# A change to a kernel

A Trainium2 kernel in Tile. Each change is traced through the code before it is run; then its result is given, and at the end why.

## The inputs

From the reference program:

~~~python
kernel_name = 'mk_conv_seq_d2_conv_nhwc256_c2f12c'
~~~

The reference program's inputs, by name, type and shape:

~~~text
x: float32 [4, 64, 64, 256]
L0_conv_Wf: float32 [256, 32]
L0_conv_bf: float32 [32]
L0_conv_Wg: float32 [256, 32]
L0_conv_bg: float32 [32]
L0_conv_Wh: float32 [256, 128]
L0_conv_bh: float32 [128]
L0_conv_Wo: float32 [128, 256]
L0_conv_bo: float32 [256]
L1_conv_Wq: float32 [256, 256]
L1_conv_Wk: float32 [256, 256]
L1_conv_Wv1: float32 [256, 256]
L1_conv_Wv2: float32 [256, 256]
L1_conv_Wo: float32 [256, 256]
L1_conv_ln_agg_g: float32 [256]
L1_conv_ln_agg_b: float32 [256]
L1_conv_W1: float32 [256, 512]
L1_conv_b1: float32 [512]
L1_conv_W2: float32 [512, 256]
L1_conv_b2: float32 [256]
L1_conv_ln_out_g: float32 [256]
L1_conv_ln_out_b: float32 [256]
~~~

## The kernel

This version passes the check below. Parts that the changes do not touch are left out, as marked.

~~~python
import math
from contextlib import ExitStack
import concourse.bass as bass
import concourse.tile as tile
from concourse import mybir
from concourse.bass import ts
from concourse.masks import make_identity
from concourse._compat import with_exitstack
F32 = mybir.dt.float32
BF16 = mybir.dt.bfloat16
AF = mybir.ActivationFunctionType
ALU = mybir.AluOpType
AX = mybir.AxisListType
P = 128
C = 256
CQK = 32
T = 4096
N = 64
D = 32
NPAIR = 4
IG = 8
NIG = N // IG
QB = 512
NQB = T // QB
NP = T // 256
NKC = T // P
LN_EPS = 1e-5
@with_exitstack
def attention_then_triangle_kernel(
    ctx: ExitStack,
    tc: tile.TileContext,
    x, Wf, bf, Wg, bg, Wh, bh, Wo0, bo,
    Wq, Wk, Wv1, Wv2, Wo1, lag, lab, W1, b1, W2, b2, log_, lob,
    out,
):
    nc = tc.nc
    NB = x.shape[0]
    xf = x.rearrange("b h w c -> b (h w) c")
    outf = out.rearrange("b h w c -> b (h w) c")
    const = ctx.enter_context(tc.tile_pool(name="const", bufs=1))
    big = ctx.enter_context(tc.tile_pool(name="big", bufs=1))
    work = ctx.enter_context(tc.tile_pool(name="work", bufs=2))
    small = ctx.enter_context(tc.tile_pool(name="small", bufs=3))
    dram = ctx.enter_context(tc.tile_pool(name="dram", bufs=2, space=bass.MemoryType.DRAM))
    psA = ctx.enter_context(tc.tile_pool(name="psA", bufs=2, space=bass.MemoryType.PSUM))
    psB = ctx.enter_context(tc.tile_pool(name="psB", bufs=2, space=bass.MemoryType.PSUM))
    psC = ctx.enter_context(tc.tile_pool(name="psC", bufs=2, space=bass.MemoryType.PSUM))
    def pa(name):
        return psA.tile([P, 2, 512], F32, tag="a", name=name)
    def pb(name):
        return psB.tile([P, 512], F32, tag="b", name=name)
    def pc(name):
        return psC.tile([P, 512], F32, tag="c", name=name)
    def ctile(shape, name):
        return const.tile(shape, F32, tag=name, name=name)
    scale1 = 1.0 / math.sqrt(D)
    nc.scalar.preload_act_table_set("natural_log_exp_and_others")
    ident = ctile([P, P], "ident")
    make_identity(nc, ident)
    ones_b = const.tile([P, P], BF16, tag="ones", name="ones")
    nc.gpsimd.memset(ones_b, 1.0)
    ones_f = ctile([P, P], "ones_f")
# ... lines 63 to 82 stand in the diff
    wv2_sb = wload(Wv2, "wv2", 2, C)
    w1_sb = wload(W1, "w1", 2, 2 * C)
# ... lines 85 to 105 stand in the diff
    wo1_sb = ctile([P, 2, C], "wo1")
    def load_wo1():
        src = Wo1.rearrange("(q h c d) n -> q d c h n", q=NPAIR, h=2, c=4)
        for pair in range(NPAIR):
# ... lines 110 to 180 stand in the diff
            nc.vector.tensor_reduce(m, mx, AX.X, ALU.max)
            ps = pb("row")
            for n in range(4):
                nc.tensor.matmul(
                    ps[:, ts(n, P)], m[:, n : n + 1].to_broadcast([P, P]), ident, start=True, stop=True
                )
            row = work.tile([P, QB], BF16, tag="attP", name="row")
            nc.scalar.mul(row, ps, -1.0)
            return row
        def pieces(qb):
            mx = small.tile([P, 4, 8], F32, tag="mx", name="mx", bufs=2)
            return mx, [(qb * 4 + n, t) for n in range(4) for t in range(8)]
        row = {}
        if safe:
            mx, todo = pieces(0)
            for qc, t in todo:
                max_piece(qc, t, mx)
            row[0] = max_row(mx)
        e, o_ps, esum, oT, ends = {}, {}, {}, {}, {}
        def scores(g):
            qb, k = divmod(g, 8)
            tt, n = divmod(k, 4)
            s_ps = [pa("s") for _ in range(2)]
            for r in range(4):
                rows = slice(32 * r, 32 * r + 32)
                nc.tensor.matmul(
                    s_ps[r // 2][:, r % 2, :], fT[rows, tt, ts(n, P)], gT[rows, ts(qb, QB)],
                    start=True, stop=not safe,
                )
            for r in range(4 if safe else 0):
                one = slice(32 * r, 32 * r + 1)
                nc.tensor.matmul(
                    s_ps[r // 2][:, r % 2, :], ones_b[one, :], row[qb][one, :], start=False, stop=True
                )
            e[g] = work.tile([P, 4, QB], F32, tag="k8", name="e")
            for j in range(2):
                nc.scalar.activation(e[g][:, 2 * j : 2 * j + 2, :], s_ps[j], AF.Exp)
        def values(g):
            qb, k = divmod(g, 8)
            tt, n = divmod(k, 4)
            if k == 0:
                o_ps[qb] = pc("o")
                esum[qb] = work.tile([P, 4, QB], F32, tag="Rp", name="esum")
# ... lines 224 to 230 stand in the diff
                nc.vector.tensor_copy(esum[qb], es)
            else:
                nc.vector.tensor_tensor(esum[qb], esum[qb], es, ALU.add)
            if k == 7:
                for w in (2, 1):
                    nc.vector.tensor_tensor(
                        esum[qb][:, 0:w, :], esum[qb][:, 0:w, :], esum[qb][:, w : 2 * w, :], ALU.add
                    )
        def norm(qb):
            den, part = pb("den"), esum.pop(qb)[:, 0, :]
            nc.tensor.matmul(den, ones_f, part, start=True, stop=True)
            rec = work.tile([P, QB], F32, tag="es", name="rec0")
            nc.vector.reciprocal(rec, den)
            oT[qb] = work.tile([P, QB], F32, tag="hT", name="oT")
            nc.vector.tensor_tensor(oT[qb], o_ps.pop(qb), rec, ALU.mult)
            ends[qb] = ((den, ALU.min), (part, ALU.max))
        def bounds(qb):
            for j, (t, op) in enumerate(ends.pop(qb)):
# ... lines 249 to 272 stand in the diff
                    ps.rearrange("p (i o l) -> p i o l", o=2, l=32), scale1,
                )
                queue.dma_start(
                    out=io["q"][rows, :, ts(qb, 8), :].rearrange("c o i l -> c o (i l)"),
                    in_=st.rearrange("p (o x) -> p o x", o=2),
                )
                return
            nc.scalar.copy(st, ps)
            if name == "k":
                queue.dma_start(out=io["k"][rows, col], in_=st)
            else:
                queue.dma_start(
# ... lines 285 to 299 stand in the diff
                in_=st.rearrange("p (n c) -> p n c", n=2),
            )
        parts = [
            [norm, bounds],
            [output],
            [lambda qb: proj(qb, "q", 0)],
            [lambda qb: proj(qb, "k", 0), lambda qb: proj(qb, "v2", 0)],
            [lambda qb: proj1(qb, 0)],
            [lambda qb: proj1(qb, 1), lambda qb: proj(qb, "q", 1)],
# ... lines 309 to 339 stand in the diff
            self.b, self.io, self.safe = b, io, safe
# ... lines 341 to 361 stand in the diff
                self.S[pair] = big.tile([P, N, N], F32, tag="S", name="S", bufs=2)
            qk = self.qk[pair]
            q = qk[:, 0, :].rearrange("p (i l) -> p l i", l=32)
            k = qk[:, 1, :].rearrange("p (l j) -> p l j", j=N)
            sp = pa("sp").rearrange("p o (l i) -> p o l i", i=N)
            for n in range(8):
                for h in range(2):
                    for lh in range(2):
                        rows = slice(64 * lh + 32 * h, 64 * lh + 32 * h + 32)
                        nc.tensor.matmul(
                            sp[ts(h, 64), lh, n, :], k[rows, u * 8 + n, :], q[rows, u * 8 + n, :],
                            start=True, stop=True,
                        )
            self.sp = (pair, u, sp)
        def take_scores(self):
            pair, u, sp = self.sp
            for lh in range(2):
                l0 = lh * 32 + u * 8
                nc.scalar.activation(
                    self.S[pair][:, :, l0 : l0 + 8].rearrange("p i l -> p l i"), sp[:, lh],
                    AF.Copy if self.safe else AF.Exp,
                )
        def sums(self, step):
            pair, ig = divmod(step, NIG)
            rows = self.S[pair][:, ts(ig, IG), :]
            if self.safe:
                nmx = small.tile([P, IG], F32, tag="mxl", name="mxl")
                nc.vector.tensor_reduce(nmx, rows, AX.X, ALU.max, negate=True)
                den = small.tile([P, IG], F32, tag="den", name="den")
                for i in range(IG):
                    nc.scalar.activation(rows[:, i, :], rows[:, i, :], AF.Exp, bias=nmx[:, i : i + 1])
# ... lines 393 to 398 left out
        def weights(self, step):
            rows, rec = self.rec
            self.e = work.tile([P, IG, N], F32, tag="es", name="es")
            for i in range(IG):
                nc.scalar.mul(self.e[:, i, :], rows[:, i, :], rec[:, i : i + 1])
# ... lines 404 to 407 left out
        def turn(self, step):
            att = pc("att").rearrange("p (n x) -> p n x", n=4)
            for n in range(4):
                nc.tensor.transpose(
                    att[:, n, :], self.e[:, 2 * n : 2 * n + 2, :].rearrange("p i l -> p (i l)"), ident
                )
            k = self.npool(step)
            attP = work.tile([P, 3, N], F32, tag="attP", name="attP")
            nc.scalar.copy(attP[:, 0:k, :], att.rearrange("p n (h j) -> p (n h) j", h=2)[:, 8 - k : 8, :])
            self.att[step] = (att, attP)
        def fetch_v1(self, step):
            if step >= NSTEP:
                return
            pair, ig = divmod(step, NIG)
            self.v1[step] = work.tile([P, 4, 2 * D], F32, tag="v1c", name="v1c")
            nc.sync.dma_start(
                out=self.v1[step],
                in_=self.io["v1"][ts(ig, 512), ts(pair, 64)].rearrange("(n p) c -> p n c", p=P),
            )
        def stationary(self, step):
            w, v1 = wsel[step % 2], self.v1.pop(step)
            for i2 in range(2):
                half = slice(64 * i2, 64 * i2 + 64)
                for h in range(2):
                    c0 = 32 * h + 8 * i2
                    nc.scalar.copy(
                        w[half, :, :, c0 : c0 + 8], v1[half, :, ts(h, D)].rearrange("p n (c d) -> p n c d", d=8)
                    )
# ... lines 436 to 439 left out
        def product(self, step, m):
# ... lines 441 to 443 left out
            if m >= 8 - k:
                R = work.tile([P, D, N], F32, tag="Rp", name="Rp")
                eng, src = nc.gpsimd, attP[:, m - 8 + k, :]
            else:
                R = work.tile([P, D, N], F32, tag="R", name="R", bufs=3)
                eng, src = nc.vector, att[:, n, ts(h, 64)]
            v2 = self.v2[step // NIG]
            eng.tensor_tensor(R, src.unsqueeze(1).to_broadcast([P, D, N]), v2[:, h], ALU.mult)
            self.R[m] = R
        def accumulate(self, step, m):
# ... lines 454 to 456 left out
            acc, w, R = self.acc[n // 2], wsel[step % 2], self.R.pop(m)
# ... lines 458 to 466 left out
        def store(self, step):
            pair, ig = divmod(step, NIG)
# ... lines 469 to 475 left out
    class Tokens:
        def __init__(self):
            self.ios = []
            self.h, self.hT, self.hid, self.z, self.zp, self.hps = {}, {}, {}, {}, {}, {}
            self.mv = self.rs = None
        def load(self, tt):
            b, t = divmod(tt, NP)
            if b >= len(self.ios):
                return
            io = self.ios[b]
            self.A = work.tile([P, 2, 4, N], F32, tag="A", name="A", bufs=1)
            for c in range(2):
                for o in range(2):
                    nc.sync.dma_start(out=self.A[:, c, o : 4 : 2, :], in_=io["a"][ts(c, P), o, ts(t, 2), :])
            self.yc = work.tile([P, 2, 256], F32, tag="yc", name="yc", bufs=1)
            nc.sync.dma_start(out=self.yc, in_=io["y"][:, ts(t, 256)].rearrange("(c p) t -> p c t", p=P))
        def heads(self, tt, n, psum=pb):
            if n == 0:
                self.hps[tt] = psum("hp").rearrange("p (n c) -> p n c", n=2)
            hp = self.hps[tt]
            for cc in range(2):
                nc.tensor.matmul(
                    hp[:, n, :], self.A[:, cc, ts(n, 2), :].rearrange("p i j -> p (i j)"), wo1_sb[:, cc, :],
                    start=(cc == 0), stop=False,
                )
            for cc in range(2):
                nc.tensor.matmul(
                    hp[:, n, ts(cc, P)], self.yc[:, cc, ts(n, P)], ident, start=False, stop=(cc == 1)
                )
        def stats(self, src, k):
            if self.mv is None:
                self.mv = small.tile([P, 4, 2], F32, tag="mv", name="mv")
            for n in range(2):
                st = small.tile([P, 6], F32, tag="st", name="st")
                nc.vector.bn_stats(st, src[:, n, :])
                nc.vector.bn_aggr(self.mv[:, k + n, :], st)
        def stats_a(self, tt):
            self.stats(self.hps[tt], 0)
# ... lines 514 to 517 left out
        def roots(self, k0, k1):
            ln = small.tile([P, 4], F32, tag="ln", name="ln")
            nc.scalar.activation(ln[:, k0:k1], self.mv[:, k0:k1, 1], AF.Ln, bias=eps_t)
            self.rs = small.tile([P, 4], F32, tag="rs", name="rs")
            nc.scalar.activation(self.rs[:, k0:k1], ln[:, k0:k1], AF.Exp, scale=-0.5)
        def polish(self, k0, k1, eng):
            mv, rs = self.mv[:, k0:k1], self.rs[:, k0:k1]
            t = small.tile([P, 2, 4], F32, tag="nt", name="nt")
            t0, t1 = t[:, 0, k0:k1], t[:, 1, k0:k1]
# ... lines 527 to 536 left out
        def affine(self, dst, src, k):
            for n in range(2):
                nc.scalar.activation(
                    dst[:, n, :], src[:, n, :], AF.Identity,
                    bias=self.rn[:, 1, k + n : k + n + 1], scale=self.rn[:, 0, k + n : k + n + 1],
                )
        def affine_a(self, tt):
            self.h[tt] = work.tile([P, 2, C], F32, tag="h", name="h", bufs=1)
            self.affine(self.h[tt], self.hps.pop(tt), 0)
        def affine_o(self, tt):
            self.affine(self.z[tt], self.z[tt], 2)
        def turn(self, tt):
            h = self.h[tt]
            tp = pb("htp").rearrange("p (c t) -> p c t", c=2)
            for cc in range(2):
                for n in range(2):
                    nc.tensor.transpose(tp[:, cc, ts(n, P)], h[:, n, ts(cc, P)], ident)
            hT = work.tile([P, 2, 256], F32, tag="hT", name="hT")
            for cc in range(2):
                nc.scalar.activation(
                    hT[:, cc, :], tp[:, cc, :], AF.Identity, bias=lab_sb[:, cc : cc + 1], scale=lag_sb[:, cc : cc + 1]
                )
            self.hT[tt] = hT
        def residue(self, tt):
            h = self.h.pop(tt)
            z = self.z[tt] = work.tile([P, 2, C], F32, tag="s4", name="z")
            nc.gpsimd.tensor_tensor(z, h, lag_bc.unsqueeze(1).to_broadcast([P, 2, C]), ALU.mult)
            nc.gpsimd.tensor_tensor(z, z, lb2_bc.unsqueeze(1).to_broadcast([P, 2, C]), ALU.add)
        def hidden(self, tt, fc, wide=False):
            if fc == 0:
                self.hid[tt] = work.tile([P, 4, 256], F32, tag="hid", name="hid", bufs=1)
            if wide and fc == 0:
                self.wide = pa("mp").rearrange("p o (f t) -> p o f t", f=2)
            if fc % 2 == 0:
                self.mp = self.wide[:, fc // 2] if wide else pb("mp").rearrange("p (f t) -> p f t", f=2)
            for cc in range(2):
                nc.tensor.matmul(
                    self.mp[:, fc % 2, :], w1_sb[:, cc, ts(fc, P)], self.hT[tt][:, cc, :],
                    start=(cc == 0), stop=(cc == 1),
                )
            return self.mp
        def rectify(self, tt, fc, mp):
            nc.scalar.activation(
                self.hid[tt][:, fc, :], mp[:, fc % 2, :], AF.Relu, bias=b1_sb[:, fc : fc + 1]
            )
# ... lines 582 to 589 left out
        def finish(self, tt, eng=nc.gpsimd):
# ... lines 591 to 595 left out
        def alone(self, t0, t1):
            V = nc.vector
            for n in range(2):
                self.heads(t0 + 1, n, psum=pc)
            self.load(t0 + 2)
            self.stats_a(t0 + 1)
            self.roots(0, 2)
            self.polish(0, 2, V)
            for tt in range(t0, t1):
                one, two, before = tt + 1 < t1, tt + 2 < t1, tt > t0
                if before:
                    mps = [self.hidden(tt, fc, wide=True) for fc in range(4)]
                    for fc in range(4):
                        self.rectify(tt, fc, mps[fc])
                if one:
                    self.affine_a(tt + 1)
# ... lines 612 to 614 left out
                if two:
                    for n in range(2):
                        self.heads(tt + 2, n, psum=pc)
                    self.load(tt + 3)
                if one:
                    self.turn(tt + 1)
                    self.residue(tt + 1)
                for n in range(2):
                    self.outputs(tt, n)
                if two:
                    self.stats_a(tt + 2)
                self.stats_o(tt)
                k0 = 0 if two else 2
                self.roots(k0, 4)
# ... lines 629 to 676 stand in the diff
            more = step + 1 < NSTEP
            now = t0 + step // 2
            nxt = now + 1
# ... lines 680 to 685 stand in the diff
            if step == 1:
                L.fetch_qk(1)
            if scored:
                L.scores(pair + 1, ig // 2)
            if waiting is not None:
                L.take(step - 1, 1, waiting)
                L.store(step - 1)
            if step == 2:
                L.fetch_v2(1)
            if ig == 0 and 0 < pair < NPAIR - 1:
                L.fetch_v2(pair + 1)
            L.fetch_v1(step + 2)
            if scored:
                L.take_scores()
                if ig == 7 and pair + 2 < NPAIR:
                    L.fetch_qk(pair + 2)
            if more and not (scored and ig == NIG - 1):
                L.stationary(step + 1)
            late = scored and ig == NIG - 1
            def next_weights():
                if more:
                    L.sums(step + 1)
                    L.weights(step + 1)
            L.product(step, Q_[0])
            L.product(step, D_[0])
            if odd:
                rest.polish(0 if odd_a else 2, 4, nc.gpsimd)
# ... lines 713 to 718 stand in the diff
                next_weights()
            if odd_a:
                rest.affine_a(nxt)
            if odd:
                rest.affine_o(now)
            if even_a:
                rest.heads(nxt, 1)
                rest.load(nxt + 1)
            L.product(step, Q_[1])
            L.accumulate(step, Q_[0])
            L.product(step, D_[1])
            L.accumulate(step, D_[1])
            if more and not late:
# ... lines 732 to 741 stand in the diff
                next_weights()
            if even:
                rest.outputs(now, 1)
            if k == 3:
                L.product(step, Q_[2])
            if odd_a:
                rest.residue(nxt)
            if odd:
                rest.finish(now)
            if odd_a:
                mps = [rest.hidden(nxt, 0), rest.hidden(nxt, 1)]
# ... lines 753 to 755 left out
            if odd_a:
                rest.rectify(nxt, 0, mps[0])
                rest.rectify(nxt, 1, mps[1])
            L.accumulate(step, Q_[1])
            if odd_a:
                mps = [rest.hidden(nxt, 2), rest.hidden(nxt, 3)]
                rest.rectify(nxt, 2, mps[0])
                rest.rectify(nxt, 3, mps[1])
            if more and late:
                L.turn(step + 1)
            L.product(step, D_[4])
            if k == 3:
                L.accumulate(step, Q_[2])
            L.accumulate(step, D_[4])
            if k == 2:
                L.product(step, D_[5])
                L.accumulate(step, D_[5])
            if even:
# ... lines 774 to 795 stand in the diff
    nc.vector.tensor_reduce(lim[:, 0:1], flat, AX.X, ALU.min)
    nc.vector.tensor_reduce(lim[:, 1:2], flat, AX.X, ALU.max)
    nc.vector.tensor_scalar(lim[:, 0:1], lim[:, 0:1], 1e-25, None, ALU.is_ge)
    nc.vector.tensor_scalar(lim[:, 1:2], lim[:, 1:2], 1e25, None, ALU.is_le)
    cnt = pb("cnt")
    nc.tensor.matmul(cnt[0:1, 0:1], lim[:, 0:1], lim[:, 1:2], start=True, stop=True)
    bad = small.tile([1, 1], mybir.dt.int32, tag="bad", name="bad", bufs=1)
    nc.vector.tensor_scalar(bad, cnt[0:1, 0:1], float(P), None, ALU.is_lt)
    flag = nc.values_load(bad[0:1, 0:1], min_val=0, max_val=1)
    with tc.If(flag > 0):
        run(safe=True)
# ... lines 807 to 813 left out
def kernel(**inputs):
# ... lines 815 to 821 left out
    for name in _INS:
        a = _np.ascontiguousarray(inputs[name])
        arrays[f"in_{name}_dram"] = a
        args.append(nc.dram_tensor(f"in_{name}_dram", a.shape, _mybir.dt.from_np(a.dtype), kind="ExternalInput").ap())
    for i, (shape, dtype) in enumerate(_OUTS):
        dt = _mybir.dt.from_np(_np.dtype(dtype))
        args.append(nc.dram_tensor(f"out_{i}_dram", shape, dt, kind="ExternalOutput").ap())
# ... lines 829 to 833 left out
~~~

## The check

Each version is built for the chip and then run in the instruction-level simulator with its race detector on. The run must end, and the outputs must be finite and agree with the reference within bounds. A version can fail by a data race, a semaphore race, a deadlock, NaN or inf, wrong values, a read of memory that it has not written, or a refusal by the build. The simulator fills memory that was never written with NaN and refuses most reads of bytes that still belong to an earlier tile. Tile gives a tile its slot at its first write; tiles of one tag take their slots in the order in which the code first writes them, while other ready work may be reordered; a deadlock over slots is found when the kernel is built.

## Change 1, to the kernel above

~~~diff
--- before.py
+++ after.py
@@ -63,20 +63,28 @@
     nc.gpsimd.memset(ones_f, 1.0)
     eps_t = ctile([P, 1], "eps")
     nc.gpsimd.memset(eps_t, LN_EPS)
-    def wload(src, name, kc, n):
+    def wload(src, name, kc, n, queue=nc.gpsimd):
         w = ctile([P, kc, n], name)
-        nc.scalar.dma_start(out=w, in_=src.rearrange("(c p) n -> p c n", p=P))
+        queue.dma_start(out=w, in_=src.rearrange("(c p) n -> p c n", p=P))
         return w
-    wf_sb = wload(Wf, "wf", 2, CQK)
     wg_sb = ctile([P, 2, P], "wg")
     bias_f = ctile([P, 1], "bias_f")
     bias_g = ctile([P, 1], "bias_g")
     for r in range(4):
         nc.scalar.dma_start(out=wg_sb[:, :, ts(r, CQK)], in_=Wg.rearrange("(c p) n -> p c n", p=P))
-        for bt, bsrc in ((bias_f, bf), (bias_g, bg)):
-            nc.scalar.dma_start(out=bt[ts(r, CQK), :], in_=bsrc.rearrange("(n o) -> n o", o=1))
-    wh_sb = wload(Wh, "wh", 2, 128)
+    wh_sb = wload(Wh, "wh", 2, 128, nc.scalar)
+    for r in range(4):
+        nc.scalar.dma_start(out=bias_g[ts(r, CQK), :], in_=bg.rearrange("(n o) -> n o", o=1))
+    wf_sb = wload(Wf, "wf", 2, CQK, nc.scalar)
+    for r in range(4):
+        nc.scalar.dma_start(out=bias_f[ts(r, CQK), :], in_=bf.rearrange("(n o) -> n o", o=1))
+    def column(src, n, name):
+        t = ctile([P, n], name)
+        nc.gpsimd.dma_start(out=t, in_=src.rearrange("(c p) -> p c", p=P))
+        return t
     wo0_sb = wload(Wo0, "wo0", 1, C)
+    bo_sb = column(bo, 2, "bo_sb")
+    bh_sb = column(bh, 1, "bh_sb")
     wq_sb = wload(Wq, "wq", 2, C)
     wk_sb = wload(Wk, "wk", 2, C)
     wv1_sb = wload(Wv1, "wv1", 2, C)
@@ -85,21 +93,15 @@
     w2_sb = wload(W2, "w2", 4, C)
     def brow(src, n, name):
         t = ctile([P, n], name)
-        nc.scalar.dma_start(out=t, in_=src.partition_broadcast(P))
+        nc.gpsimd.dma_start(out=t, in_=src.partition_broadcast(P))
         return t
-    bh_bc = brow(bh, 128, "bh_bc")
     lag_bc = brow(lag, C, "lag_bc")
     lb2_bc = brow(lab, C, "lb2_bc")
     log_bc = brow(log_, C, "log_bc")
     lob_bc = brow(lob, C, "lob_bc")
     b2_bc = work.tile([P, C], F32, tag="hT", name="b2_bc")
-    nc.scalar.dma_start(out=b2_bc, in_=b2.partition_broadcast(P))
+    nc.gpsimd.dma_start(out=b2_bc, in_=b2.partition_broadcast(P))
     nc.gpsimd.tensor_tensor(lb2_bc, lb2_bc, b2_bc, ALU.add)
-    def column(src, n, name):
-        t = ctile([P, n], name)
-        nc.scalar.dma_start(out=t, in_=src.rearrange("(c p) -> p c", p=P))
-        return t
-    bo_sb = column(bo, 2, "bo_sb")
     lag_sb = column(lag, 2, "lag_sb")
     lab_sb = column(lab, 2, "lab_sb")
     b1_sb = column(b1, 4, "b1_sb")
@@ -110,71 +112,174 @@
             for d in range(8):
                 p0 = 64 * (pair % 2) + 8 * d
                 nc.sync.dma_start(out=wo1_sb[p0 : p0 + 8, pair // 2, :], in_=src[pair, d])
+    def fold_bias():
+        ps = pb("fold")
+        for cc in range(2):
+            nc.tensor.matmul(ps[:, cc : cc + 1], wo0_sb[:, 0, ts(cc, P)], bh_sb, start=True, stop=True)
+        nc.vector.tensor_tensor(bo_sb, bo_sb, ps[:, 0:2], ALU.add)
     dens = ctile([P, NB, 256 + 16], "dens")
     wsel = [ctile([P, 4, 4, 48], f"wsel{n}") for n in range(2)]
     for t in wsel:
         nc.gpsimd.memset(t, 0.0)
-    def layer0(b, safe, rest):
-        yT = [big.tile([P, T], F32, tag="S", name="yT", bufs=2) for _ in range(2)]
-        gT = big.tile([P, T], F32, tag="v2", name="gT", bufs=2)
-        fgB = big.tile([P, 4 * 1024], F32, tag="qk", name="fgB")
-        gB = fgB[:, 0:2048].bitcast(BF16)
-        fB = fgB[:, 2048:2560].bitcast(BF16).rearrange("p (t k) -> p t k", t=2)
-        fT = fgB[:, 3072:4096].rearrange("p (t k) -> p t k", t=2)
-        v = big.tile([P, NKC, P], F32, tag="v2", name="v", bufs=2)
+    class Front:
+        def alloc(self, name):
+            if name == "g":
+                self.gT = big.tile([P, T], F32, tag="v2", name="gT", bufs=2)
+            elif name == "f":
+                self.fT = work.tile([P, 2, 512], F32, tag="hid", name="fT", bufs=1)
+            elif name == "lo":
+                lo = big.tile([P, 4096], F32, tag="qk", name="vlo")
+                self.fB = lo[:, 2048:2560].bitcast(BF16).rearrange("p (t k) -> p t k", t=2)
+                self.v = [lo[:, 0:2048].rearrange("p (n d) -> p n d", d=P)]
+            elif name == "hi":
+                hi = big.tile([P, 4096], F32, tag="v2", name="vhi", bufs=2)
+                self.gB = hi[:, 2048:4096].bitcast(BF16)
+                self.v.append(hi[:, 0:2048].rearrange("p (n d) -> p n d", d=P))
+            else:
+                if name == "x0":
+                    self.yT = []
+                self.yT.append(big.tile([P, T], F32, tag="S", name="yT", bufs=2))
+        def reduced(self):
+            for q in range(8):
+                nc.gpsimd.tensor_copy(self.gB[:, ts(q, 512)], self.gT[:, ts(q, 512)])
+            nc.gpsimd.tensor_copy(self.fB, self.fT)
+    def front0(b):
+        F = Front()
+        for name in ("x0", "x1", "g", "f", "lo", "hi"):
+            F.alloc(name)
+        xt = {}
+        def turned(q):
+            if q % 2 == 0:
+                xt[q // 2] = work.tile([P, 8, C], F32, tag="R", name="xt", bufs=3)
+            t = xt[q // 2][:, q % 2 * 4 : q % 2 * 4 + 4, :]
+            nc.sync.dma_start(out=t, in_=xf[b, ts(q, 512), :].rearrange("(n p) c -> p n c", p=P))
+            tp = pa("tp")
+            for cc in range(2):
+                for n in range(4):
+                    nc.tensor.transpose(tp[:, cc, ts(n, P)], t[:, n, ts(cc, P)], ident)
+            nc.scalar.copy(F.yT[0][:, ts(q, 512)], tp[:, 0, :])
+            nc.vector.tensor_copy(F.yT[1][:, ts(q, 512)], tp[:, 1, :])
+        turned(0)
+        for q in range(8):
+            if q < 7:
+                turned(q + 1)
+            col = ts(q, 512)
+            ps = pb("g")
+            for cc in range(2):
+                nc.tensor.matmul(ps, wg_sb[:, cc, :], F.yT[cc][:, col], start=(cc == 0), stop=(cc == 1))
+            nc.scalar.activation(F.gT[:, col], ps, AF.Identity, bias=bias_g)
+            ps = pc("vp")
+            for n in range(4):
+                for cc in range(2):
+                    nc.tensor.matmul(
+                        ps[:, ts(n, P)], F.yT[cc][:, ts(q * 4 + n, P)], wh_sb[:, cc, :],
+                        start=(cc == 0), stop=(cc == 1),
+                    )
+            nc.vector.tensor_copy(
+                F.v[q // 4][:, q % 4 * 4 : q % 4 * 4 + 4, :], ps.rearrange("p (n d) -> p n d", n=4)
+            )
+            if q % 4 == 3:
+                tt = q // 4
+                ps = pb("f")
+                for cc in range(2):
+                    for r in range(4):
+                        nc.tensor.matmul(
+                            ps[32 * r : 32 * r + 32, :], wf_sb[:, cc, :], F.yT[cc][:, ts(tt * 4 + r, QB)],
+                            start=(cc == 0), stop=(cc == 1),
+                        )
+                nc.scalar.activation(F.fT[:, tt, :], ps, AF.Identity, bias=bias_f)
+        return F
+    class Ahead:
+        def __init__(self):
+            shapes = {"x": [C, T], "v": [P, NKC, P], "g": [8, P, P], "f": [8, P, P]}
+            self.d = {
+                b: {n: dram.tile(sh, F32, tag="ah" + n, name="ah" + n, bufs=NB - 1) for n, sh in shapes.items()}
+                for b in range(1, NB)
+            }
+            self.n = 8 * (NB - 1)
+        def load(self, s):
+            if s < self.n:
+                self.x = work.tile([P, 4, C], F32, tag="hid", name="xin", bufs=1)
+                nc.sync.dma_start(
+                    out=self.x, in_=xf[1 + s // 8, ts(s % 8, 512), :].rearrange("(n p) c -> p n c", p=P)
+                )
+        def turned(self, s):
+            self.xT = []
+            col = ts(s % 8, 512)
+            for cc in range(2):
+                tp = pb("tp")
+                for n in range(4):
+                    nc.tensor.transpose(tp[:, ts(n, P)], self.x[:, n, ts(cc, P)], ident)
+                t = work.tile([P, 512], F32, tag="hT", name="xT")
+                self.xT.append(t)
+                nc.scalar.copy(t, tp)
+                nc.sync.dma_start(out=self.d[1 + s // 8]["x"][ts(cc, P), col], in_=t)
+        def values(self, s):
+            ps = pb("vp")
+            for n in range(4):
+                for cc in range(2):
+                    nc.tensor.matmul(
+                        ps[:, ts(n, P)], self.xT[cc][:, ts(n, P)], wh_sb[:, cc, :],
+                        start=(cc == 0), stop=(cc == 1),
+                    )
+            t = work.tile([P, 4, P], F32, tag="s4", name="va")
+            nc.scalar.copy(t, ps.rearrange("p (n d) -> p n d", n=4))
+            nc.sync.dma_start(out=self.d[1 + s // 8]["v"][:, s % 8 * 4 : s % 8 * 4 + 4, :], in_=t)
+        def factors(self, s):
+            ps = pb("gf").rearrange("p (w t) -> p w t", w=4)
+            for w, wt in enumerate((wg_sb, wf_sb)):
+                for cc in range(2):
+                    for n in range(4):
+                        nc.tensor.matmul(
+                            ps[32 * n : 32 * n + 32, w, :], wt[:, cc, 0:CQK], self.xT[cc][:, ts(n, P)],
+                            start=(cc == 0), stop=(cc == 1),
+                        )
+            t = work.tile([P, 2, C], F32, tag="h", name="gf", bufs=1)
+            for w, (n, bias) in enumerate((("g", bias_g), ("f", bias_f))):
+                nc.scalar.activation(t[:, w, 0:P], ps[:, w, :], AF.Identity, bias=bias)
+                nc.sync.dma_start(out=self.d[1 + s // 8][n][s % 8], in_=t[:, w, 0:P])
+        def fetch(self, F, b, step):
+            d = self.d[b]
+            if step == 24:
+                F.alloc("g")
+            if 24 <= step < 28:
+                nc.sync.dma_start(
+                    out=F.gT[ts(step - 24, CQK), :].rearrange("c (q t) -> c q t", t=P),
+                    in_=d["g"].rearrange("q (n c) t -> c (q n) t", n=4),
+                )
+            if step == 28:
+                F.alloc("lo")
+                nc.sync.dma_start(out=F.v[0], in_=d["v"][:, 0:16, :])
+            if step == 29:
+                F.alloc("x0")
+            if 29 <= step < 31:
+                half = ts(step - 29, T // 2)
+                nc.sync.dma_start(out=F.yT[0][:, half], in_=d["x"][0:P, half])
+            if step == 31:
+                F.alloc("f")
+                for q in range(8):
+                    nc.sync.dma_start(
+                        out=F.fT[ts(q % 4, CQK), q // 4, :].rearrange("c (n t) -> c n t", t=P),
+                        in_=d["f"][q].rearrange("(n c) t -> c n t", n=4),
+                    )
+            if step == 32:
+                F.alloc("hi")
+                nc.sync.dma_start(out=F.v[1], in_=d["v"][:, 16:32, :])
+                F.alloc("x1")
+                nc.sync.dma_start(out=F.yT[1], in_=d["x"][P : 2 * P, :])
+    def layer0(b, F, safe, rest):
+        yT, gT, fT = F.yT, F.gT, F.fT
+        if safe:
+            F.reduced()
         io = {n: dram.tile([C, T], F32, tag=n, name=n) for n in ("k", "y")}
         io["q"] = dram.tile([C, 2, N, 32], F32, tag="q", name="q")
         io["v2"] = dram.tile([N, C, N], F32, tag="v2", name="v2d")
         io["v1"] = dram.tile([T, C], F32, tag="v1", name="v1d")
-        for c8 in range(4):
-            xt = work.tile([P, 8, C], F32, tag="R", name="xt", bufs=3)
-            nc.sync.dma_start(
-                out=xt, in_=xf[b, ts(c8, 1024), :].rearrange("(n p) c -> p n c", p=P)
-            )
-            for q in range(2):
-                for cc in range(2):
-                    tp = pb("tp")
-                    for n in range(4):
-                        nc.tensor.transpose(tp[:, ts(n, P)], xt[:, q * 4 + n, ts(cc, P)], ident)
-                    nc.any.tensor_copy(yT[cc][:, ts(c8 * 2 + q, 512)], tp)
-            for q in range(2):
-                col = ts(c8 * 2 + q, 512)
-                ps = pb("g")
-                for cc in range(2):
-                    nc.tensor.matmul(ps, wg_sb[:, cc, :], yT[cc][:, col], start=(cc == 0), stop=(cc == 1))
-                nc.scalar.activation(gT[:, col], ps, AF.Identity, bias=bias_g)
-                if safe:
-                    nc.gpsimd.tensor_copy(gB[:, col], gT[:, col])
-                ps = pb("vp")
-                for n in range(4):
-                    tok = (c8 * 2 + q) * 4 + n
-                    for cc in range(2):
-                        nc.tensor.matmul(
-                            ps[:, ts(n, P)], yT[cc][:, ts(tok, P)], wh_sb[:, cc, :],
-                            start=(cc == 0), stop=(cc == 1),
-                        )
-                nc.vector.tensor_tensor(
-                    v[:, (c8 * 2 + q) * 4 : (c8 * 2 + q) * 4 + 4, :],
-                    ps.rearrange("p (n d) -> p n d", n=4),
-                    bh_bc.unsqueeze(1).to_broadcast([P, 4, P]),
-                    ALU.add,
-                )
-            if c8 % 2 == 1:
-                tt = c8 // 2
-                ps = pb("f")
-                for cc in range(2):
-                    for r in range(4):
-                        nc.tensor.matmul(
-                            ps[32 * r : 32 * r + 32, :], wf_sb[:, cc, :], yT[cc][:, ts(tt * 4 + r, QB)],
-                            start=(cc == 0), stop=(cc == 1),
-                        )
-                nc.scalar.activation(fT[:, tt, :], ps, AF.Identity, bias=bias_f)
-                if safe:
-                    nc.gpsimd.tensor_copy(fB[:, tt, :], fT[:, tt, :])
+        L = Layer1(b, io, safe)
         def max_piece(qc, t, mx):
             rows = slice(32 * (t % 4), 32 * (t % 4) + 32)
             ps = pb("mxp")
-            nc.tensor.matmul(ps, gB[rows, ts(qc, P)], fB[rows, t // 4, :], start=True, stop=True)
+            nc.tensor.matmul(ps, F.gB[rows, ts(qc, P)], F.fB[rows, t // 4, :], start=True, stop=True)
             nc.vector.tensor_reduce(mx[:, qc % 4, t : t + 1], ps, AX.X, ALU.max)
         def max_row(mx):
             m = small.tile([P, 4], F32, tag="m", name="m")
@@ -224,7 +329,7 @@
             es = e.pop(g)
             for r in range(4):
                 nc.tensor.matmul(
-                    o_ps[qb], v[:, (tt * 4 + r) * 4 + n, :], es[:, r, :],
+                    o_ps[qb], F.v[tt][:, r * 4 + n, :], es[:, r, :],
                     start=(k == 0 and r == 0), stop=(k == 7 and r == 3),
                 )
             if k == 0:
@@ -249,24 +354,27 @@
                 if not safe:
                     c0 = 256 + 2 * qb + j
                     nc.vector.tensor_reduce(dens[:, b, c0 : c0 + 1], t, AX.X, op)
-        def output(qb):
+        def y(qb, cc):
+            return yT[cc][:, ts(qb, QB)] if qb < last else stage[2][:, 2 + cc, :]
+        def output(qb, ps=None):
             col = ts(qb, QB)
             o = oT.pop(qb)
             for cc in range(2):
-                y_ps = pb("y")
+                y_ps = pb("y") if ps is None else ps[:, cc, :]
                 nc.tensor.matmul(y_ps, wo0_sb[:, 0, ts(cc, P)], o, start=True, stop=True)
                 nc.vector.scalar_tensor_tensor(
-                    yT[cc][:, col], y_ps, bo_sb[:, cc : cc + 1], yT[cc][:, col], ALU.add, ALU.add
-                )
-                nc.sync.dma_start(out=io["y"][ts(cc, P), col], in_=yT[cc][:, col])
-        def proj(qb, name, m, queue=nc.sync):
-            col = ts(qb, QB)
+                    y(qb, cc), y_ps, bo_sb[:, cc : cc + 1], yT[cc][:, col], ALU.add, ALU.add
+                )
+                nc.sync.dma_start(out=io["y"][ts(cc, P), col], in_=y(qb, cc))
+        def staged(st):
+            return work.tile([P, 512], F32, tag="st", name="st", bufs=3) if st is None else st
+        def proj(qb, name, m, ps=None, st=None, queue=nc.sync):
+            col, rows = ts(qb, QB), ts(m, P)
             w = {"q": wq_sb, "k": wk_sb, "v2": wv2_sb}[name]
-            ps = pb("proj")
+            ps = pb("proj") if ps is None else ps
             for cc in range(2):
-                nc.tensor.matmul(ps, w[:, cc, ts(m, P)], yT[cc][:, col], start=(cc == 0), stop=(cc == 1))
-            st = work.tile([P, 512], F32, tag="st", name="st", bufs=3)
-            rows = ts(m, P)
+                nc.tensor.matmul(ps, w[:, cc, rows], y(qb, cc), start=(cc == 0), stop=(cc == 1))
+            st = staged(st)
             if name == "q":
                 nc.scalar.mul(
                     st.rearrange("p (o i l) -> p i o l", o=2, l=32),
@@ -285,15 +393,15 @@
                     out=io["v2"][ts(qb, 8), rows, :].rearrange("l c j -> c l j"),
                     in_=st.rearrange("p (l j) -> p l j", j=N),
                 )
-        def proj1(qb, m, queue=nc.sync):
-            ps = pb("v1p")
+        def proj1(qb, m, ps=None, st=None, queue=nc.sync):
+            ps = pb("v1p") if ps is None else ps
             for n in range(2):
                 for cc in range(2):
                     nc.tensor.matmul(
-                        ps[:, ts(n, C)], yT[cc][:, ts(qb * 4 + m * 2 + n, P)], wv1_sb[:, cc, :],
+                        ps[:, ts(n, C)], y(qb, cc)[:, ts(m * 2 + n, P)], wv1_sb[:, cc, :],
                         start=(cc == 0), stop=(cc == 1),
                     )
-            st = work.tile([P, 512], F32, tag="st", name="st", bufs=3)
+            st = staged(st)
             nc.scalar.copy(st, ps)
             queue.dma_start(
                 out=io["v1"][ts(qb * 2 + m, 256), :].rearrange("(n p) c -> p n c", p=P),
@@ -309,31 +417,74 @@
             [lambda qb: proj(qb, "k", 1)],
             [lambda qb: proj(qb, "v2", 1)],
         ]
-        with tc.manual_schedule():
-            scores(0)
-            for g in range(8 * NQB):
-                qb, k = divmod(g, 8)
-                if safe and k == 0 and qb + 1 < NQB:
-                    mx, todo = pieces(qb + 1)
-                    for qc, t in todo:
-                        max_piece(qc, t, mx)
-                    row[qb + 1] = max_row(mx)
-                if g + 1 < 8 * NQB:
-                    scores(g + 1)
-                values(g)
-                if qb > 0:
-                    for part in parts[k]:
-                        part(qb - 1)
-                if g == 8 * NQB - 4 and b > 0:
+        last = NQB - 1
+        scores(0)
+        for g in range(8 * NQB):
+            qb, k = divmod(g, 8)
+            if safe and k == 0 and qb + 1 < NQB:
+                mx, todo = pieces(qb + 1)
+                for qc, t in todo:
+                    max_piece(qc, t, mx)
+                row[qb + 1] = max_row(mx)
+            if g + 1 < 8 * NQB:
+                scores(g + 1)
+            values(g)
+            if qb > 0 and not (qb == last and k >= 6):
+                for part in parts[k]:
+                    part(qb - 1)
+            if qb == last and k == 3:
+                L.fetch_v1(0)
+                L.fetch_v1(1)
+            if qb == last and k == 5:
+                if b > 0:
                     rest.load(NP * (b - 1))
-        last = NQB - 1
-        return io, {
-            "norm": lambda: norm(last),
-            "bounds": lambda: bounds(last),
-            "output": lambda: output(last),
-            "proj": lambda name, m, queue=nc.sync: proj(last, name, m, queue),
-            "proj1": lambda m, queue=nc.sync: proj1(last, m, queue),
-        }
+                L.fetch_qk(0, 0)
+        L.fetch_v2(0, 0)
+        old, t0 = b > 0, NP * (b - 1)
+        norm(last)
+        if old:
+            for n in range(2):
+                rest.heads(t0, n, psum=pc)
+            rest.stats_a(t0)
+            rest.roots(0, 2)
+            rest.polish(0, 2, nc.gpsimd)
+        stage = [work.tile([P, 4, QB], F32, tag="R", name="stage", bufs=3) for _ in range(3)]
+        two = pa("proj2")
+        proj(last - 1, "k", 1, two[:, 0, :], stage[0][:, 0, :])
+        proj(last - 1, "v2", 1, two[:, 1, :], stage[0][:, 1, :])
+        output(last, pa("y2"))
+        bounds(last)
+        if old:
+            rest.affine_a(t0)
+            rest.turn(t0)
+        two = pa("proj2")
+        proj(last, "q", 0, two[:, 0, :], stage[0][:, 2, :])
+        proj(last, "k", 0, two[:, 1, :], stage[0][:, 3, :])
+        L.fetch_qk(0, 1)
+        if old:
+            rest.load(t0 + 1)
+            rest.residue(t0)
+            mps = [rest.hidden(t0, fc, wide=True) for fc in range(4)]
+            for fc in range(4):
+                rest.rectify(t0, fc, mps[fc])
+        proj(last, "v2", 0, None, stage[1][:, 0, :], nc.scalar)
+        L.fetch_v2(0, 1)
+        proj1(last, 0, None, stage[1][:, 1, :], nc.scalar)
+        more = [
+            lambda: proj1(last, 1, None, stage[1][:, 2, :], nc.scalar),
+            lambda: proj(last, "q", 1, None, stage[1][:, 3, :], nc.scalar),
+            lambda: proj(last, "k", 1, None, stage[2][:, 0, :], nc.scalar),
+            lambda: proj(last, "v2", 1, None, stage[2][:, 1, :], nc.scalar),
+        ]
+        for u in range(4):
+            L.scores(0, u)
+            L.take_scores()
+            more[u]()
+        L.sums(0)
+        L.weights(0)
+        L.turn(0)
+        L.stationary(0)
+        return L
     NSTEP = NPAIR * NIG
     class Layer1:
         def __init__(self, b, io, safe):
@@ -341,21 +492,32 @@
             self.aT = dram.tile([C, 2, N // 2, N], F32, tag="aT", name="aT")
             io["a"] = self.aT
             self.S, self.v2, self.qk, self.v1, self.att, self.ao = {}, {}, {}, {}, {}, {}
-        def fetch_qk(self, pair):
-            io = self.io
-            qk = self.qk[pair] = big.tile([P, 2, 2048], F32, tag="qk", name="qk")
+        def fetch_qk(self, pair, part=None):
+            io, rows = self.io, ts(pair, 64)
+            if part != 1:
+                self.qk[pair] = big.tile([P, 2, 2048], F32, tag="qk", name="qk")
+            qk = self.qk[pair]
+            i0, i1 = ((0, 56), (56, 64))[part] if part is not None else (0, 64)
             for lh in range(2):
                 half = slice(64 * lh, 64 * lh + 64)
                 nc.sync.dma_start(
-                    out=qk[half, 0, :], in_=io["q"][ts(pair, 64), lh, :, :].rearrange("c i l -> c (i l)")
-                )
-                nc.sync.dma_start(out=qk[half, 1, :], in_=io["k"][ts(pair, 64), ts(lh, 2048)])
-        def fetch_v2(self, pair):
-            v2 = self.v2[pair] = big.tile([P, 2, D, N], F32, tag="v2", name="v2", bufs=2)
+                    out=qk[half, 0, 32 * i0 : 32 * i1],
+                    in_=io["q"][rows, lh, i0:i1, :].rearrange("c i l -> c (i l)"),
+                )
+                a, e = max(i0 - 32 * lh, 0) * N, min(i1 - 32 * lh, 32) * N
+                if a < e:
+                    nc.sync.dma_start(
+                        out=qk[half, 1, a:e], in_=io["k"][rows, 2048 * lh + a : 2048 * lh + e]
+                    )
+        def fetch_v2(self, pair, part=None):
+            if part != 1:
+                self.v2[pair] = big.tile([P, 2, D, N], F32, tag="v2", name="v2", bufs=2)
+            v2 = self.v2[pair].rearrange("p h d j -> p (h d j)")
+            l0, l1 = ((0, 56), (56, 64))[part] if part is not None else (0, 64)
             for i2 in range(2):
                 nc.sync.dma_start(
-                    out=v2[64 * i2 : 64 * i2 + 64, :, :, :].rearrange("l h d j -> l (h d j)"),
-                    in_=self.io["v2"][:, ts(pair, 64), :].rearrange("l c j -> l (c j)"),
+                    out=v2[64 * i2 + l0 : 64 * i2 + l1, :],
+                    in_=self.io["v2"][l0:l1, ts(pair, 64), :].rearrange("l c j -> l (c j)"),
                 )
         def scores(self, pair, u):
             if u == 0:
@@ -629,48 +791,12 @@
                 self.polish(k0, 4, V)
             self.affine_o(t1 - 1)
             self.finish(t1 - 1, V)
-    def run_layer1(b, io, closing, safe, rest):
-        L = Layer1(b, io, safe)
+    def run_layer1(b, L, rest, ahead, F):
         old = b > 0
         t0 = NP * (b - 1)
         t1 = NP * b + (b == NB - 1)
-        closing["norm"]()
-        if old:
-            for n in range(2):
-                rest.heads(t0, n, psum=pc)
-            rest.stats_a(t0)
-            rest.roots(0, 2)
-            rest.polish(0, 2, nc.gpsimd)
-        closing["output"]()
-        closing["bounds"]()
-        if old:
-            rest.affine_a(t0)
-        for name in ("q", "k"):
-            closing["proj"](name, 0)
-        L.fetch_qk(0)
-        L.fetch_v1(0)
-        if old:
-            rest.turn(t0)
-            rest.residue(t0)
-        for m in range(2):
-            closing["proj1"](m, nc.scalar)
-        closing["proj"]("v2", 0, nc.scalar)
-        L.fetch_v2(0)
-        L.fetch_v1(1)
-        if old:
-            rest.load(t0 + 1)
-            mps = [rest.hidden(t0, fc, wide=True) for fc in range(4)]
-            for fc in range(4):
-                rest.rectify(t0, fc, mps[fc])
-        for name in ("q", "k", "v2"):
-            closing["proj"](name, 1, nc.scalar)
-        for u in range(4):
-            L.scores(0, u)
-            L.take_scores()
-        L.sums(0)
-        L.weights(0)
-        L.turn(0)
-        L.stationary(0)
+        if b == 0:
+            ahead.load(0)
         waiting = None
         for step in range(NSTEP):
             pair, ig = divmod(step, NIG)
@@ -680,6 +806,8 @@
             even, odd = old and step % 2 == 0, old and step % 2 == 1
             even_a, odd_a = even and nxt < t1, odd and nxt < t1
             L.begin(step)
+            if F is not None:
+                ahead.fetch(F, b + 1, step)
             k = L.npool(step)
             D_, Q_ = list(range(8 - k)), list(range(8 - k, 8))
             scored = step % 2 == 1 and pair + 1 < NPAIR
@@ -713,6 +841,10 @@
             if even_a:
                 rest.heads(nxt, 0)
             L.accumulate(step, D_[0])
+            forward = b == 0 and step < ahead.n
+            if forward:
+                ahead.turned(step)
+                ahead.load(step + 1)
             if more and late:
                 L.stationary(step + 1)
             if not late:
@@ -732,10 +864,14 @@
                 L.turn(step + 1)
             if even:
                 rest.outputs(now, 0)
+            if forward:
+                ahead.values(step)
             L.product(step, D_[2])
             L.accumulate(step, D_[2])
             if odd_a:
                 rest.turn(nxt)
+            if forward:
+                ahead.factors(step)
             if even_a:
                 rest.stats_a(nxt)
             if late:
@@ -774,22 +910,26 @@
                 rest.stats_o(now)
                 rest.roots(0 if even_a else 2, 4)
             waiting = L.acc[1]
+        if F is not None:
+            ahead.fetch(F, b + 1, NSTEP)
         L.take(NSTEP - 1, 1, waiting)
         L.store(NSTEP - 1)
     def run(safe):
-        rest = Tokens()
-        for b in range(NB):
-            io, closing = layer0(b, safe, rest)
-            if b == 0 and not safe:
+        rest, ahead = Tokens(), Ahead()
+        with tc.manual_schedule():
+            F = front0(0)
+            if not safe:
                 load_wo1()
-            with tc.manual_schedule():
-                if b == NB - 1:
-                    rest.ios.append(io)
-                run_layer1(b, io, closing, safe, rest)
-                if b < NB - 1:
-                    rest.ios.append(io)
-                else:
-                    rest.alone(NP * b, NP * (b + 1))
+                fold_bias()
+            for b in range(NB):
+                L = layer0(b, F, safe, rest)
+                F = Front() if b + 1 < NB else None
+                if F is None:
+                    rest.ios.append(L.io)
+                run_layer1(b, L, rest, ahead, F)
+                if F is not None:
+                    rest.ios.append(L.io)
+            rest.alone(NP * (NB - 1), NP * NB)
     run(safe=False)
     lim = small.tile([P, 2], F32, tag="lim", name="lim", bufs=1)
     flat = dens.rearrange("p b n -> p (b n)")
~~~

### Trace

1. The diff in order.
   - Weight loads: the DMAs move between the scalar and gpsimd queues. `bh_bc` goes; `bh_sb` [P,1] comes.
   - `fold_bias`: two matmuls into `pb`, added to `bo_sb`.
   - `Front`: tags `v2` (gT, vhi), `hid` (fT), `qk` (vlo), `S` (yT).
   - `front0`: the batch-0 prologue, in `R`, `pa`, `pb` and `pc`.
   - `Ahead`: later batches' x, v, g, f computed in batch 0 into DRAM, through `hid`, `hT`, `s4`, `h`; `fetch` reads them back at steps 24 to 32.
   - `layer0`: `F.v[tt]`, the last block's y in `stage` (tag `R`), an early `L`, split fetches, closing work inlined.
   - `fetch_qk` and `fetch_v2` gain `part`; `run_layer1` and `run` are rewired.

2. Bias. Is dropping bh from v exact? The output is Wo0ᵀ(Σe·v/den). The weights sum to 1, so the bias adds Wo0ᵀbh. `fold_bias` writes columns 0 and 1 of `ps`. The second `start=True` clears bits and leaves column 0's data, as the Trainium skill's PSUM page states, and neither column accumulates further. VectorE reads one PSUM operand. `run(safe=True)` skips the fold, so `bo_sb` is changed once.

3. `front0`. `turned(0)` fills xt[0] rows 0..3; q=0 then calls `turned(1)` for rows 4..7; q=7 calls none. Each `turned` writes both banks of a `pa` tile; ScalarE reads bank 0 and VectorE reads bank 1, so the readers never meet in a bank. v chunk q*4+n goes to `F.v[q // 4]` at q%4*4+n. The reader takes `F.v[tt][:, r * 4 + n, :]`, global chunk (tt*4+r)*4+n: for tt=1, r=3, n=3 that is 31, index 15 of `v[1]`. It agrees. At q=3 and q=7 the four columns of yT that the f projection needs are present.

4. Overlap inside vlo and vhi. vlo is 4096 floats: v[0] takes 0..2047 (16×128), fB takes 2048..2559, which is 1024 bf16 = 2×512. vhi: v[1] takes 0..2047, gB takes 2048..4095, which is 4096 bf16. They are disjoint. In safe mode `F.reduced()` writes fB and all eight pieces of gB before `max_piece` reads them.

5. `Ahead` layout. For s=9, `1 + s // 8` is batch 2, columns 512..1023. `factors` puts g of token s%8*512+n*128+t, channel c, at row 32n+c. The load `"q (n c) t -> c (q n) t"` has q stride 16384 = 4×4096, so (q n) merges and yields token chunk 4q+n. Steps 24..27 write gT partitions 0, 32, 64, 96 onward: the four replicas. fT takes piece q at partitions 32*(q%4), half q//4, matching `wf_sb` use at `tt * 4 + r`. Do the start flags in `factors` clash? The four n outputs lie in different quadrants, and w=0 is finished before w=1 starts, so a cleared bit hits no open sum. All operands span K=128, so no different row tiles share the bank.

6. Tag `hid`, one slot. In batch 0 fT is last read in `scores(63)`, then `ahead.load(0)`. Each step runs `turned(step)` before `load(step + 1)`, so the next load follows the transposes. `alloc("f")` is at step 31. For batch b≥1 with F present, t1 = NP*b = t0+16; at step 31 nxt = t0+16, so `odd_a` is false and no hidden tile is made. The last `outputs` are at step 30. If NB were 5, `turned(31)` would stand after the f load in code; that load would wait on transposes whose input was loaded at step 30, which is no cycle by itself. The closing `rest.hidden` of the next batch comes after `scores(63)`.

7. Tag `v2`, two slots: g, hi, v2[0], v2[1], v2[2], v2[3], then the next g and hi. v2[0] is taken after the loop, when gT has had its last read. v2[1] at step 2 replaces hi, whose last reader is `values(63)`. The next g at step 24 replaces v2[2], last used in step 23; hi after step 31 replaces v2[3]. Tag `S`: x0 at step 29 takes S[2], last read by weights(23); x1 takes S[3], last read by weights(31) in step 30. Tag `qk`: vlo at step 28 follows qk[3], whose scores end at step 23.

8. Is vlo overwritten too early by `L.fetch_qk(0, 0)`? It stands at qb=7, k=5. v[0] is used for tt=0, k=0..3, and fB by pieces for qb+1≤7, at qb=6. All reads precede it.

9. Split fetch bounds. Part 0 has i 0..55. For k: lh=0 gives 0..2048, lh=1 gives 0..1536, tokens up to 3584 = 7×512. Blocks 0..6 of q m=0 and k m=0 are written by k=2 and k=3 of qb=7. Part 1: lh=0 gives a=3584, e=2048, skipped; lh=1 gives 1536..2048. q covers 56..63 on both halves. v2 part 0 takes l 0..55, and v2 m=0 of block 6 ran at k=3. Part 1 follows `proj(last, "v2", 0, ...)`, and the DRAM dependency orders it though the queues differ. With part None both halves are whole. Nothing is read unwritten.

10. Stage slices. Could a projection overwrite y? y is stage[2] slices 2 and 3. Projections use stage[0] 0..3, stage[1] 0..3 and stage[2] 0, 1. `output(last)` writes y before any projection of the last block. stage[2] is first written before stage[1], but three slots serve three tiles, so no wait forms. parts[6] and parts[7] of block 6 are skipped at k≥6 and are the two `proj(last - 1, ...)` calls. S[0] may then take yT[0]'s slot, because `more` reads stage.

11. PSUM waits in closing. den stays in `pb` until `bounds(last)`; between, the projections and y use `pa` and heads use `pc`, so two `pb` slots suffice. Both o tiles are released by their norms before heads, and the `pa` tiles are copied out in order.

12. Sync queue head-of-line. `fetch` at step 32 waits on product(31), in code before `take(31, 1)`. The product does not need that take or its store. `rest.load(NP * (b - 1))` finds ios[b-1], appended after the previous layer 1. Heads of step 28 were the last readers of A. `begin` and parts of `accumulate` are left out, and are unchanged.

13. Space. The half-KiB `bh_bc` goes; xin, fT, xT, va and gf fit their tags' sizes (4, 4, 2, 2, 2 KiB). vlo and vhi are 16 KiB, as before.

14. Weighing. No fault was met. The riskiest access is the early `L.fetch_qk(0, 0)` into vlo's slot, closed by `F.v[tt]` with tt=1 from k=4 and by the bounds 0..55. The forecast is that the version passes, with leftover risk in the unprinted accumulator lines.

Verdict before the run: it passes the check (chance of passing: 83 in 100).

### Result

The version passed the check. It also gave the right result on a Trainium2 chip.

## Why change 1 passed

A near version deadlocked:

~~~text
DeadlockException: Deadlock detected!
Tile S_1901 (needed by I-1935, InstActivation from kernel.py::539) is waiting for a slot of tag 'S' (without tag= or offset=, a tile's tag is its name) of pool 'big' (bufs=2); all of that tag's slots are held by yT_164, yT_165.
Tile sp_1984 (needed by I-1985, InstMatmult from kernel.py::530) is waiting for a slot of tag 'a' of pool 'psA' (bufs=2); all of that tag's slots are held by sp_1902, sp_1944.
Tile v1c_2090 (needed by I-2091, InstDMACopy from kernel.py::582) is waiting for a slot of tag 'v1c' (without tag= or offset=, a tile's tag is its name) of pool 'work' (bufs=2); all of that tag's slots are held by v1c_1765, v1c_1767.
[cut]
~~~

From that version to this one (the hunks that bear on the fault; 4 others are left out):

~~~diff
--- before.py
+++ after.py
@@ -354,4 +355,6 @@
                     c0 = 256 + 2 * qb + j
                     nc.vector.tensor_reduce(dens[:, b, c0 : c0 + 1], t, AX.X, op)
+        def y(qb, cc):
+            return yT[cc][:, ts(qb, QB)] if qb < last else stage[2][:, 2 + cc, :]
         def output(qb, ps=None):
             col = ts(qb, QB)
@@ -361,7 +364,7 @@
                 nc.tensor.matmul(y_ps, wo0_sb[:, 0, ts(cc, P)], o, start=True, stop=True)
                 nc.vector.scalar_tensor_tensor(
-                    yT[cc][:, col], y_ps, bo_sb[:, cc : cc + 1], yT[cc][:, col], ALU.add, ALU.add
-                )
-                nc.sync.dma_start(out=io["y"][ts(cc, P), col], in_=yT[cc][:, col])
+                    y(qb, cc), y_ps, bo_sb[:, cc : cc + 1], yT[cc][:, col], ALU.add, ALU.add
+                )
+                nc.sync.dma_start(out=io["y"][ts(cc, P), col], in_=y(qb, cc))
         def staged(st):
             return work.tile([P, 512], F32, tag="st", name="st", bufs=3) if st is None else st
@@ -371,5 +374,5 @@
             ps = pb("proj") if ps is None else ps
             for cc in range(2):
-                nc.tensor.matmul(ps, w[:, cc, rows], yT[cc][:, col], start=(cc == 0), stop=(cc == 1))
+                nc.tensor.matmul(ps, w[:, cc, rows], y(qb, cc), start=(cc == 0), stop=(cc == 1))
             st = staged(st)
             if name == "q":
@@ -396,5 +399,5 @@
                 for cc in range(2):
                     nc.tensor.matmul(
-                        ps[:, ts(n, C)], yT[cc][:, ts(qb * 4 + m * 2 + n, P)], wv1_sb[:, cc, :],
+                        ps[:, ts(n, C)], y(qb, cc)[:, ts(m * 2 + n, P)], wv1_sb[:, cc, :],
                         start=(cc == 0), stop=(cc == 1),
                     )
~~~

The closing is where it could most easily have broken. Tag `S` has two slots, held by yT[0] and yT[1]. The first `L.take_scores()` writes S[0] before `more[0]` to `more[3]` project the last block.

`y(qb, cc)` returns `stage[2][:, 2 + cc, :]` for that block, and `output` writes it there. The last reads of yT therefore precede the first write of S[0].

The near version read `yT[cc]` in `proj` and `proj1`. The message shows S_1901, needed by an activation, waiting while yT_164 and yT_165 hold both slots. That write blocks ScalarE, so the evacuations behind it cannot free score tiles. sp_1902 and sp_1944 fill tag `a`, and the third score tile's matmul I-1985 waits. Behind it in code stand the `k` and `v2` projections, whose reads would release yT. That last link is likely, read from code order, since the message names no reader. The v1c wait is likely downstream.

The deciding rule, from the message and the stated slot rule: a tile gets its slot at its first write and, when all of that tag's slots are held, only once an earlier tile of the tag is released. Code order under `tc.manual_schedule()` closes the cycle.

The trace in hindsight. The forecast was right. Step 10 decided it: S[0] may take a yT slot "because `more` reads stage". Step 14 ranked the early `L.fetch_qk(0, 0)` as riskiest; the near run shows the sharper edge was S[0]. Step 11 tested the `pb` and `pa` waits without linking the score tiles to S. The result settles the slot order of tags `S`, `R`, `v2`, `qk` and `hid` for the batch count tested. The five-batch case in step 6 is not run. Steps 12 and 14 left the unprinted `begin` and `accumulate` lines open.

To carry over. Under `tc.manual_schedule()`, when closing work is moved past the first write of a tile that reuses a slot, check that every read of the old holder stands before that write in code, or that no later read waits, directly or not, on the blocked engine, for instance behind a PSUM slot which that engine must free.
